# A change to a kernel

A Trainium2 kernel in raw Bass. Each change is traced through the code before it is run; then its result is given, and at the end why.

## The inputs

From the reference program:

~~~python
kernel_name = 'mk_flamingo_gated_d1_seqx_r4_68bb3c'
~~~

The reference program's inputs, by name, type and shape:

~~~text
x: float32 [16, 112, 512]
ctx_512: float32 [16, 375, 128]
g_xattn: float32 [1]
g_ffn: float32 [1]
L0_xattn_Wq: float32 [2048, 512]
L0_xattn_w_kc_q: float32 [16, 128, 384]
L0_xattn_w_kc_kv: float32 [16, 128, 128]
L0_xattn_W_qr: float32 [16, 384, 64]
L0_xattn_W_kr: float32 [16, 128, 64]
L0_xattn_Wo: float32 [512, 2048]
L0_ffn_gate_w: float32 [64, 512]
L0_ffn_gu_w: float32 [64, 256, 512]
L0_ffn_dp_w: float32 [64, 512, 128]
L0_ffn_sh_gate_w: float32 [128, 512]
L0_ffn_sh_up_w: float32 [128, 512]
L0_ffn_sh_down_w: float32 [512, 128]
L0_ffn_sh_gate1_w: float32 [1, 512]
~~~

## The kernel

This version passes the check below. Parts that the changes do not touch are left out, as marked.

~~~python
from contextlib import ExitStack
import numpy as np
import concourse.bass as bass
from concourse import mybir
F32 = mybir.dt.float32
F32R = mybir.dt.float32r
I32 = mybir.dt.int32
U32 = mybir.dt.uint32
ALU = mybir.AluOpType
ACT = mybir.ActivationFunctionType
AX_X = mybir.AxisListType.X
B, S, C = 16, 112, 512
L, D = 375, 128
H, K, Q, R = 16, 128, 384, 64
E, I, TOP = 64, 128, 8
EPS = 1e-5
P = 128
CJ = C // P
QC = 3
# ... lines 20 to 23 left out
GB = 4
NG = B // GB
GT = GB * S
ROWS = H * S
RT = ROWS // P
# ... lines 29 to 73 left out
NBK = -(-RT // 4)
TB = 4
TURN_LAG, ATTEND_LAG = 4, 2
ROPE_STEPS = ("cos", "sin left", "sin right", "add", "high", "low")
# ... lines 78 to 84 stand in the diff
SCATTERS = {"scatter low": range(TOP // 2), "scatter high": range(TOP // 2, TOP),
            **{f"scatter {k}": range(k, k + 1) for k in range(TOP)}}
NR = 16
R_TOP, R_LEFT, R_MASK, R_CHOSEN, R_SHIFT, R_EACH, R_RANKED, R_POS, R_COUNT = 1, 3, 4, 5, 6, 7, 12, 15, 16
# ... lines 89 to 93 left out
NF, NO, NX, NW, NV, NP = 3, 4, 8, 2, 4, 4
V_LATE_WEIGHTS, V_LATE_TOKENS = range(NV, NV + 6), range(NV + 6, NV + 9)
V_LATE = range(NV, NV + 9)
LAST_RING = [h for h in range(H) if h not in V_LATE]
# ... lines 98 to 103 left out
def left_over(g):
    return [*range((g + 1) * GB - LEFT[g], (g + 1) * GB)]
def slots(g, i):
    at = START[LEFT[g]][i]
    whole = {"turn": at + 2, "router": at + 4, "choose": at + 5, "rank": at + 7, "place": at + 8}
    if g:
        whole.update({f"scatter {k}": at + 9 + k for k in range(TOP)})
    return {"stats": max(0, at - 2), "norm": max(1, at - 1), **(whole if i < GB - LEFT[g] else {})}
def between(g, slot):
    if g == 0:
        return []
    if g == 2 and slot in BEHIND_FILL_AT:
        n = BEHIND_FILL_AT.index(slot)
# ... lines 117 to 120 left out
def held(p):
    if p == NG:
        return [B - 3, B - 2]
# ... lines 124 to 131 stand in the diff
LATE = {HALF + 1: ("norm", FIRST_LATE), HALF + 2: ("turn", FIRST_LATE), HALF + 3: ("norm", FIRST_LATE + 1),
        HALF + 4: ("router", FIRST_LATE), HALF + 5: ("choose", FIRST_LATE), HALF + 6: ("norm", FIRST_LATE + 2),
        HALF + 7: ("rank", FIRST_LATE), HALF + 8: ("place", FIRST_LATE), HALF + 9: ("scatter low", FIRST_LATE),
        HALF + 11: ("scatter high", FIRST_LATE)}
LAST = B - 1
END = [(step, LAST) for step in ("keep", "stats", "norm", "turn", "router", "choose", "rank", "place", "order",
# ... lines 138 to 140 left out
def rope_done(m):
    return ROPES * (m // QC) + (2, 4, 7)[m % QC]
def scaled_by(n):
    g, t = n // (GB * RT), n % (GB * RT) + 2
    if g == NG - 1 and HALF <= t:
        if n % 2 and t - HALF in POOL_FREE:
# ... lines 147 to 150 left out
for _n in range(B * RT):
    SCALED[_n] = scaled_by(_n), sum(scaled_by(m) == scaled_by(_n) for m in range(_n + 1))
def route_banks(b):
    if b == LAST:
# ... lines 155 to 163 stand in the diff
    return min(TB * blk + TB - 1, RT - 1)
def attend_at(t):
    i = t - TURN_LAG - ATTEND_LAG
# ... lines 167 to 169 left out
    return (b, tile // TB) if tile % TB == TB - 1 or tile == RT - 1 else None
# ... lines 171 to 177 left out
def rows_put(x):
    return sum(TILES[y][1] for y in range(x % NY, x + 1, NY))
def build(nc, a, out):
    with ExitStack() as ctx:
        def kept(name, shape, dt=F32):
            return ctx.enter_context(nc.sbuf_tensor(name, shape, dt))
        def sem(name):
            return ctx.enter_context(nc.semaphore(name))
        bank = [ctx.enter_context(nc.psum_tensor(f"bank{i}", [P, 512], F32)) for i in range(8)]
# ... lines 187 to 199 left out
        before = kept("before", [S, S])
# ... lines 201 to 220 left out
        tanh_g = kept("tanh_g", [P, 2])
# ... lines 222 to 228 left out
        def sb(name, shape, dt=F32):
            return att_ctx.enter_context(nc.sbuf_tensor(name, shape, dt))
        with ExitStack() as late_ctx:
            v_late = [[late_ctx.enter_context(nc.sbuf_tensor(f"v_late{h}{p}", [D, C], F32R)) for p in "hl"]
# ... lines 233 to 242 left out
        v_w = [[sb(f"v_w{i}{p}", [D, C], F32R) for p in "hl"] for i in range(2)]
# ... lines 244 to 246 left out
        with ExitStack() as late_ctx:
            v_late += [[late_ctx.enter_context(nc.sbuf_tensor(f"v_late{h}{p}", [D, C], F32R)) for p in "hl"]
# ... lines 249 to 256 left out
        row_max = sb("row_max", [P, NP])
# ... lines 258 to 273 left out
        with ExitStack() as turn_ctx:
            def turn_sb(name, shape, dt=F32):
                return turn_ctx.enter_context(nc.sbuf_tensor(name, shape, dt))
# ... lines 277 to 280 left out
        prob = [sb(f"prob{i}", [P, L]) for i in range(NP)]
        prob_t = [[sb(f"prob_t{i}{p}", [LP, LJ, TB * P], F32R) for p in "hl"] for i in range(2)]
        q_t = [sb(f"q_t{p}", [D, GB, H, S], F32R) for p in "hl"]
        def q_rows(part, b, at, width):
            return q_t[part][:, b % GB, :, :].rearrange("d h s -> d (h s)")[:, at:at + width]
        att_ctx.close()
        with ExitStack() as expert_ctx:
            def expert_sb(name, shape, dt=F32):
                return expert_ctx.enter_context(nc.sbuf_tensor(name, shape, dt))
# ... lines 290 to 331 left out
        s_v_late = sem("s_v_late")
# ... lines 333 to 338 left out
        s_vl = [sem(f"s_vl{i}") for i in range(NV)]
# ... lines 340 to 345 left out
        s_ql, s_rope, s_radd = sem("s_ql"), sem("s_rope"), sem("s_radd")
        s_qd, s_qd_hi, s_qd_lo = sem("s_qd"), sem("s_qd_hi"), sem("s_qd_lo")
        s_krope, s_kt, s_kt_hi, s_kt_lo = sem("s_krope"), sem("s_kt"), sem("s_kt_hi"), sem("s_kt_lo")
        s_score, s_max, s_exp, s_inv = sem("s_score"), sem("s_max"), sem("s_exp"), sem("s_inv")
        s_scaled = {who: sem(f"s_scaled_{who}") for who in ("act", "pool", "dve")}
# ... lines 351 to 356 stand in the diff
        s_base_st = [sem(f"s_base_st{i}") for i in range(2)]
        s_slots = [sem(f"s_slots{i}") for i in range(NROWS + 2)]
        s_blank = sem("s_blank")
# ... lines 360 to 370 left out
        lp = {n: sem(f"s_loop_{n}") for n in ("load", "found", "own", "next", "to", "rows", "turn", "turned",
                                              "gu", "tanh", "half", "inner", "down", "y", "stored")}
        s_loop_put = sem("s_loop_put_dma")
        s_sh_tr, s_sh_out, s_sh_tanh, s_sh_wt, s_sh_v, s_sh_w = s_qp, s_qd, s_hk_hi, s_qd_hi, s_hk_lo, s_qd_lo
        s_p_pair, s_p_add, s_p_sum, s_base_in = s_radd, s_xlow, s_x2, s_zero
        s_p_out, p_out_from = s_x[:NC], 16 * B // NX
        def wait_attention_over(eng):
            eng.wait_ge(s_route, NR * B)
# ... lines 379 to 397 left out
        def sync(sp):
# ... lines 399 to 434 left out
            def reload_wcq(n):
                if H <= n < NQ:
                    sp.wait_ge(s_ql, QC * (n - 1))
# ... lines 438 to 464 left out
            def store_v(h):
                sp.wait_ge(s_v_lo, h + 1)
                for p in range(2):
                    sp.dma_start(v_dram[h, p], v_w[h % 2][p][:].bitcast(F32)).then_inc(s_v_st[h % 2], 16)
            def load_v(n):
                if n < NG * H + len(LAST_RING):
                    h = n % H if n < NG * H else LAST_RING[n - NG * H]
                    if n >= NV:
                        sp.wait_ge(s_o, n - NV + 1)
# ... lines 474 to 477 left out
                    for p in range(2):
                        sp.dma_start(v_w[n % NV][p][:].bitcast(F32), v_dram[h, p]).then_inc(s_vl[n % NV], 16)
            def load_v_late():
# ... lines 481 to 485 left out
                for h in V_LATE:
                    for p in range(2):
                        sp.dma_start(v_late[h - V_LATE[0]][p][:].bitcast(F32), v_dram[h, p]).then_inc(s_v_late, 16)
# ... lines 489 to 495 left out
            def load_early():
                sp.wait_ge(s_o, NG * H)
# ... lines 498 to 504 left out
            def finish(step, b):
                if step == "norm":
                    sp.wait_ge(s_nm2, b + 1)
                    i = row_buffer(b)
                    sp.dma_start(xn2_dram[b * S:(b + 1) * S, :], rows[i][:, 0:C]).then_inc(s_xn2_st[i], 16)
                    sp.dma_start(base[b * S:(b + 1) * S, :], x_sb[b % NX][:]).then_inc(s_base_st[b // GB % 2], 16)
# ... lines 511 to 638 left out
            def load_parts(i):
                if i >= NC:
                    sp.wait_ge(s_p_pair, QC * NQ + i - NC + 1)
# ... lines 642 to 652 left out
        def tensor(pe):
            def products(out_ap, weights, moving, first, last):
                (wh, wl), (mh, ml) = weights, moving
                pe.matmul(out_ap, wh, mh, start=first, stop=False)
                pe.matmul(out_ap, wh, ml, start=False, stop=False)
                return pe.matmul(out_ap, wl, mh, start=False, stop=last)
            def turn_x(b):
                pe.wait_ge(s_nm1, b + 1)
                if b >= GB:
# ... lines 662 to 664 left out
                    if b % GB == 0 and b > GB:
                        pe.wait_ge(s_route, NR * (b - GB - LEFT[b // GB - 2]))
# ... lines 667 to 670 left out
            def turn_context(b):
# ... lines 672 to 678 left out
                elif b == B - GB + 1:
                    pe.wait_ge(s_route, NR * (B - GB - LEFT[NG - 2]))
# ... lines 681 to 685 left out
            def project(g, h):
# ... lines 687 to 691 left out
                    pe.wait_ge(s_wq_lo, n + 1)
                if h:
                    pe.wait_ge(s_hk_lo, n)
# ... lines 695 to 703 stand in the diff
                m.then_inc(s_qp, 1)
            def latent(g, h):
                n = g * H + h
# ... lines 707 to 709 left out
                    pe.wait_ge(s_wcq_hi, n + 1)
                    pe.wait_ge(s_wcq_lo, n + 1)
                pe.wait_ge(s_hk_lo, n + 1)
# ... lines 713 to 718 stand in the diff
                        pe.wait_ge(s_rope, rope_done(m - 4))
                    products(bank[1 + m % 4][0:QW, 0:GT], [w[:, c * QW:(c + 1) * QW] for w in wcq_s[n % 2]],
                             [x[:] for x in q_hk[h % 2]], True, True).then_inc(s_ql, 1)
            def fold_m(h):
# ... lines 723 to 725 left out
                for c in range(QC):
# ... lines 727 to 736 left out
            def to_context(g, h):
# ... lines 738 to 742 left out
                if h:
                    pe.wait_ge(s_qd_lo, n)
                for c in range(QC):
                    pe.wait_ge(s_radd, QC * n + c + 1)
                    m = pe.matmul(bank[5][:, 0:GT], m_w[n % NW][:, c, :], q_rope[h % 2][:, c, :],
                                  start=(c == 0), stop=(c == QC - 1))
                m.then_inc(s_qd, 1)
            def score_tile(g, b, t):
# ... lines 751 to 761 stand in the diff
                bk = 3 + n % 2
                who, value = SCALED[n]
                pe.wait_ge(s_scaled[who], value)
                if n >= 2:
                    pe.wait_ge(s_pt_lo, n - 1)
                if n == (B - GB) * RT + HALF - TURN_LAG:
                    pe.wait_ge(s_x2, B - GB + 1)
                    pe.wait_ge(s_x2t, B - GB)
                for j in range(LJ):
                    m = pe.transpose(bank[bk][0:LP, j * P:(j + 1) * P], prob[n % NP][:, j * LP:(j + 1) * LP], ident[:])
                m.then_inc(s_pt, 1)
            def attend(g, b, blk):
                n, width = b * NBK + blk, min(TB, RT - TB * blk) * P
                bk = 5 + n % 2
                pe.wait_ge(s_pt_lo, b * RT + block_end(blk) + 1)
                if blk == 0:
# ... lines 778 to 783 stand in the diff
                    pe.wait_ge(s_x2, B - 1)
                for j in range(LJ):
# ... lines 786 to 820 stand in the diff
                        pe.wait_ge(s_kt_lo, B)
                        pe.wait_ge(s_route, NR * b)
                    elif b in left_over(b // GB) or b > B - GB:
                        pe.wait_ge(s_x2t, b)
                    elif b < B - GB:
                        pe.wait_ge(s_route, NR * (b - 1) + R_RANKED)
                    for j in range(CJ):
                        m = pe.transpose(bank[turned][:, j * S:(j + 1) * S], rows[row_buffer(b)][:, j * P:(j + 1) * P],
                                         ident[0:S, 0:S])
                    m.then_inc(s_x2tr, 1)
                if step == "router":
                    pe.wait_ge(s_x2t, b + 1)
                    if 0 < b < B - GB and b not in left_over(b // GB):
                        pe.wait_ge(s_route, NR * (b - 1) + R_MASK)
                    if b in left_over(NG - 2):
                        pe.wait_ge(s_kt_lo, B)
                    for j in range(CJ):
                        m = pe.matmul(bank[logits][0:S, 0:E], xn2_t[:, j, :], token_w[:, j, 0:E],
# ... lines 839 to 844 stand in the diff
                if step == "order":
                    pe.wait_ge(s_route, NR * b + R_COUNT)
                    pe.matmul(bank[6][0:E, 0:P], count[:], ones[:], start=True, stop=True)
                    pe.matmul(bank[6][0:E, P:P + E], ones[:, 0:E], count[:], start=True, stop=True).then_inc(s_total, 1)
                    pe.wait_ge(s_ranked, 5)
                    pe.matmul(bank[7][:, 0:E], number[:], at_place[:], start=True, stop=True)
                    pe.matmul(bank[7][:, E:2 * E], total[:], at_place[:], start=True, stop=True).then_inc(s_total, 1)
# ... lines 852 to 854 left out
            for g in range(NG):
                for h in range(H + 2):
# ... lines 857 to 860 left out
                    if 1 <= h <= H:
                        latent(g, h - 1)
                    if g == 0 and h == CONTEXT_AT:
# ... lines 864 to 869 stand in the diff
                        fold_v(h - FOLD_AT)
                    for step, b in between(g, 2 * h + 1):
                        finish(step, b)
# ... lines 873 to 882 stand in the diff
                        turn_tile(g * GB + (t - TURN_LAG) // RT, (t - TURN_LAG) % RT)
# ... lines 884 to 896 stand in the diff
                size, tiles = TILES[x]
                pe.wait_ge(s_xg[x % NXE], 16 * (x // NXE + 1))
                for t in range(tiles):
# ... lines 900 to 933 left out
            def body(eng, r, x):
# ... lines 935 to 937 left out
                m.then_inc(lp["turn"], 1)
# ... lines 939 to 983 left out
        def vector(dve):
# ... lines 985 to 1003 left out
            def turn_context(b):
                high, low = kv_t[b % 2]
                dve.wait_ge(s_kt_hi, b + 1)
                dve.tensor_tensor(low[:, 0:L], bank[7][:, 0:L], high[:, 0:L], ALU.subtract).then_inc(s_kt_lo, 1)
# ... lines 1008 to 1019 left out
            def latent(n):
                rope, half = q_rope[n % 2], QW // 2
                for c in range(QC):
# ... lines 1023 to 1029 left out
                    if n >= 1:
                        dve.wait_ge(s_radd, QC * (n - 1) + other + 1)
                    src = bank[1 + m % 4][:, 0:GT].rearrange("p (b s) -> p b s", b=GB)
                    dve.tensor_tensor(rope[:, c, :].rearrange("p (b s) -> p b s", b=GB), src,
                                      cos_q[:, c, :].unsqueeze(1).to_broadcast([QW, GB, S]), ALU.mult).then_inc(s_rope, 1)
                    for at, to, size in ((0, 0, QW),) if c < 2 else ((0, half, half), (half, 0, half)):
                        table = sin_q[at:at + size, other, :].unsqueeze(1).to_broadcast([size, GB, S])
                        dve.tensor_tensor(q_sin[to:to + size, other, :].rearrange("p (b s) -> p b s", b=GB),
                                          src[at:at + size], table, ALU.mult).then_inc(s_rope, 1)
            def to_context(n):
                h = n % H
                dve.wait_ge(s_qd_hi, n + 1)
                dve.tensor_tensor(q_t[1][:, :, h, :], bank[5][:, 0:GT].rearrange("p (b s) -> p b s", b=GB),
                                  q_t[0][:, :, h, :], ALU.subtract).then_inc(s_qd_lo, 1)
            def score_tile(n):
                i = n % NP
# ... lines 1046 to 1052 stand in the diff
                if n >= NP:
                    who, value = SCALED[n - NP]
                    dve.wait_ge(s_scaled[who], value)
                dve.reciprocal(row_inv[:, i:i + 1], row_sum[:, i:i + 1]).then_inc(s_inv, 1)
            def normalise(n):
                i = n % NP
                if SCALED[n][0] == "dve":
                    dve.wait_ge(s_inv, n + 1)
                    dve.tensor_scalar(prob[i][:], prob[i][:], row_inv[:, i:i + 1], None, ALU.mult)\
                       .then_inc(s_scaled["dve"], 1)
            def split_low(b, t):
                n = b * RT + t
                high, low = (p[:, :, (t % TB) * P:(t % TB + 1) * P] for p in prob_t[(b * NBK + t // TB) % 2])
                dve.wait_ge(s_pt_hi, n + 1)
                dve.tensor_tensor(low, bank[3 + n % 2][0:LP, 0:LJ * P].rearrange("p (j r) -> p j r", j=LJ), high,
                                  ALU.subtract).then_inc(s_pt_lo, 1)
            def keep_context(b, blk):
                n, width = b * NBK + blk, min(TB, RT - TB * blk) * P
                dve.wait_ge(s_ctx_hi, n + 1)
                dve.tensor_tensor(q_rows(1, b, blk * TB * P, width), bank[5 + n % 2][:, 0:width],
                                  q_rows(0, b, blk * TB * P, width), ALU.subtract).then_inc(s_ctx_lo, 1)
            def stats_x2(b):
                st = ln_stats[b % GB]
                dve.wait_ge(s_x2, b + 1)
                if b >= GB:
                    dve.wait_ge(s_nm2, b - GB + 1)
                dve.bn_stats(st[:, 0:6], x_sb[b % NX][:]).then_inc(s_bn2, 1)
# ... lines 1080 to 1086 stand in the diff
                    if p == NG - 1:
# ... lines 1088 to 1096 stand in the diff
                row = rows[row_buffer(b)]
                dve.wait_ge(s_token, b + 1)
                if b:
                    dve.wait_ge(s_route, at)
                dve.max(top[:], lg).then_inc(s_route, 1)
                dve.wait_ge(s_route, at + R_TOP)
                dve.max_index(top_i[:], top[:], lg).then_inc(s_route, 1)
                dve.match_replace(out=left[:], in_to_replace=top[:], in_values=lg, imm_value=-3.4028235e38)\
                   .then_inc(s_route, 1)
                dve.wait_ge(s_route, at + R_LEFT)
                dve.tensor_tensor(mask[:], left[:], lg, ALU.not_equal).then_inc(s_route, 1)
                dve.tensor_copy(row[:, ID_AT:W_AT].rearrange("s (a k) -> s a k", a=2),
                                top_i[:].unsqueeze(1).to_broadcast([S, 2, TOP])).then_inc(s_route, 1)
                dve.tensor_scalar(small[:, 0:1], top[:, 0:1], -1.0, None, ALU.mult).then_inc(s_route, 1)
                dve.wait_ge(s_route, at + R_CHOSEN)
                each = [S, TOP, E]
                dve.tensor_tensor(scratch_e[:], expert[:].unsqueeze(1).to_broadcast(each),
                                  row[:, ID_AT:ID_AT + TOP].unsqueeze(2).to_broadcast(each), ALU.is_equal).then_inc(s_route, 1)
                dve.wait_ge(s_weigh, b + 1)
                dve.reciprocal(small[:, 2:3], small[:, 1:2]).then_inc(s_route, 1)
                dve.wait_ge(s_route, at + R_EACH + 1)
                dve.tensor_tensor(small[:, 3:4], small[:, 2:3], tanh_g[0:S, 1:2], ALU.mult).then_inc(s_route, 1)
                dve.wait_ge(s_route, at + R_EACH + 2)
                dve.tensor_scalar(row[:, W_AT:TO_AT], raised[:], small[:, 3:4], None, ALU.mult).then_inc(s_route, 1)
                dve.tensor_scalar(row[:, TO_AT:RW], own_row[:], float(b * S * KY), None, ALU.add).then_inc(s_route, 1)
            def put_in_place(b):
                at, ranks = NR * b, bank[route_banks(b)[2]][0:S, 0:E]
                dve.wait_ge(s_rank, b + 1)
                dve.tensor_tensor(rank_sb[:], ranks, expert_entries[:], ALU.add).then_inc(s_route, 1)
                dve.wait_ge(s_route, at + R_RANKED)
                dve.tensor_tensor(scratch_e[:], scratch_e[:], rank_sb[:].unsqueeze(1).to_broadcast([S, TOP, E]), ALU.mult)\
                   .then_inc(s_route, 1)
                dve.wait_ge(s_route, at + R_RANKED + 1)
                dve.tensor_reduce(place[:], scratch_e[:], AX_X, ALU.add).then_inc(s_route, 1)
                dve.wait_ge(s_route, at + R_RANKED + 2)
                dve.tensor_copy(pos_i[row_buffer(b)][:], place[:]).then_inc(s_route, 1)
                dve.tensor_tensor(count[:], count[:], mask[:], ALU.add).then_inc(s_route, 1)
            def finish(step, b):
                if step == "keep":
                    keep_x2(b)
                if step == "stats":
                    stats_x2(b)
                if step == "norm":
                    st = ln_stats[b % GB]
                    i, earlier = row_buffer(b), row_before(b)
                    if earlier is not None:
                        dve.wait_ge(s_x2tr, earlier + 1)
                        dve.wait_ge(s_xn2_st[i], 16 * row_uses(earlier))
                        dve.wait_ge(s_slots[i], 16 * TOP * row_uses(earlier))
                    dve.wait_ge(s_rs2, 2 * (b + 1))
                    dve.tensor_scalar(rows[i][:, 0:C], x_sb[b % NX][:], st[:, 6:7], st[:, 0:1], ALU.subtract, ALU.mult)\
                       .then_inc(s_nm2, 1)
                if step == "choose":
                    choose(b)
                if step == "place":
                    put_in_place(b)
                if step == "order":
                    dve.wait_ge(s_total, 1)
                    dve.tensor_copy(total[:], bank[6][0:E, 0:P]).then_inc(s_ranked, 1)
                    dve.tensor_tensor(key_own[:], bank[6][0:E, 0:1], lower_own[:], ALU.add).then_inc(s_ranked, 1)
                    dve.tensor_tensor(key[:], bank[6][0:E, P:P + E], lower_first[:], ALU.add).then_inc(s_ranked, 1)
                    dve.wait_ge(s_ranked, 3)
                    dve.tensor_scalar(left[0:E, :], key[:], key_own[:], 0.0, ALU.is_gt, ALU.add, accum_out=place_of[:])\
                       .then_inc(s_ranked, 1)
                    dve.wait_ge(s_ranked, 4)
                    dve.tensor_scalar(at_place[:], expert[0:E, :], place_of[:], None, ALU.is_equal).then_inc(s_ranked, 1)
                    dve.wait_ge(s_total, 2)
                    dve.tensor_copy(order[:], bank[7][0:1, 0:E]).then_inc(s_order, 1)
                    dve.tensor_copy(order_f[:], bank[7][:, 0:E]).then_inc(s_order, 1)
            dve.wait_ge(s_first, 32)
            for part in (*kv_t[0], *kv_t[1]):
                dve.tensor_scalar(part[:, L:L + 1], ident[:, 0:1], 0.0, None, ALU.mult).then_inc(s_pad, 1)
# ... lines 1169 to 1177 left out
            for g in range(NG):
                for h in range(H + 2):
# ... lines 1180 to 1185 left out
                    if 1 <= h <= H:
                        latent(g * H + h - 1)
                    if g == 0 and h == CONTEXT_AT:
# ... lines 1189 to 1194 stand in the diff
                        finish(step, b)
                if g == 0:
                    fold_v(H - 1)
                    dve.wait_ge(s_late, LATE_LOADED)
                for t in range(GB * RT + ALL_LAGS):
# ... lines 1200 to 1206 stand in the diff
                            choose(b)
                            put_in_place(b)
                        project_out(NG - 1)
                    if g == NG - 1 and LATE.get(t):
                        finish(*LATE.get(t))
                    if attend_at(t - 1):
                        b, blk = attend_at(t - 1)
                        keep_context(g * GB + b, blk)
                    if 0 <= t - 2 < GB * RT:
                        normalise(n - 2)
                    if 0 <= t - TURN_LAG < GB * RT:
                        split_low(g * GB + (t - TURN_LAG) // RT, (t - TURN_LAG) % RT)
# ... lines 1219 to 1237 left out
            dve.tensor_scalar(excess[:], excess[:], (TR - 1) / 2, 1.0 / TR, ALU.add, ALU.mult).then_inc(s_rounds, 1)
            dve.wait_ge(s_rounds, 2)
            dve.tensor_reduce(most[:, 0:1], excess[:], AX_X, ALU.max).then_inc(s_rounds, 1)
            dve.wait_ge(s_rounds, 3)
            dve.tensor_scalar(most[:, 1:2], most[:, 0:1], ROUND, -ROUND, ALU.add, ALU.add).then_inc(s_rounds, 1)
# ... lines 1243 to 1246 left out
            def turn(x):
# ... lines 1248 to 1261 left out
            def inner(x):
# ... lines 1263 to 1270 left out
                dve.scalar_tensor_tensor(both, half, 0.5, bank[4][:, 0:cap], ALU.mult, ALU.mult).then_inc(s_inner, 1)
# ... lines 1272 to 1277 left out
            def find_own(x):
# ... lines 1279 to 1287 left out
                dve.scalar_tensor_tensor(found[0:size, 0:n, :], row[:, :, ID_AT:W_AT], order_f[0:size, x:x + 1],
                                         row[:, :, W_AT:RW], ALU.is_equal, ALU.mult).then_inc(s_own, 1)
# ... lines 1290 to 1300 left out
            dve.tensor_scalar(l_room, bank[7][0:1, E:2 * E], float(-TR), 0.0, ALU.add, ALU.max).then_inc(s_rounds, 1)
            dve.tensor_scalar(l_first, bank[7][0:1, 0:E], float(SPAN), None, ALU.mult).then_inc(s_rounds, 1)
# ... lines 1303 to 1305 left out
            dve.tensor_tensor(starts[:], l_at, l_first, ALU.add).then_inc(s_rounds, 1)
# ... lines 1307 to 1313 left out
            def body(eng, r, x):
                row, at_x = x_g[0][0:TR, 0, :], bass.ds(x, 1)
                take(eng, "load", 32)
                eng.scalar_tensor_tensor(found[0:TR, 0, :], row[:, ID_AT:W_AT], order_f[0:TR, at_x], row[:, W_AT:RW],
                                         ALU.is_equal, ALU.mult).then_inc(lp["found"], 1)
# ... lines 1319 to 1322 left out
                eng.tensor_tensor(l_to[:], l_own[:, 1:2], spare[0:TR, 3 * NY:], ALU.max).then_inc(lp["to"], 1)
# ... lines 1324 to 1326 left out
                eng.tensor_tensor(starts[:, at_x], l_at[:, at_x], l_first[:, at_x], ALU.add).then_inc(lp["to"], 1)
                take(eng, "to", 2)
                eng.nop().then_inc(lp["rows"], 1)
                take(eng, "tanh")
                eng.scalar_tensor_tensor(e_half[0][:, 0:TR], e_tanh[0][:, 0:TR], 1.0, bank[2][:, 0:TR], ALU.add,
                                         ALU.mult).then_inc(lp["half"], 1)
                take(eng, "half")
                eng.scalar_tensor_tensor(e_inner[0][:, 0:TR], e_half[0][:, 0:TR], 0.5, bank[3][:, 0:TR], ALU.mult,
                                         ALU.mult).then_inc(lp["inner"], 1)
            behind_loop(dve, body)
            def shared_product(i):
# ... lines 1338 to 1342 left out
                dve.scalar_tensor_tensor(sh_v[i % 2][:], sh_t[i % 2][:], 1.0, gate, ALU.add, ALU.mult).then_inc(s_sh_v, 1)
# ... lines 1344 to 1348 left out
            def add_six(i):
                k = p_in[i % NC]
                dve.wait_ge(s_p_in[i % NC], 16 * (i // NC + 1))
                dve.tensor_tensor(k[:, 0:4, :], k[:, 0:4, :], k[:, 4:8, :], ALU.add).then_inc(s_p_add, 1)
                dve.wait_ge(s_p_add, B + 2 * i + 1)
                dve.tensor_tensor(k[:, 0:2, :], k[:, 0:2, :], k[:, 2:4, :], ALU.add).then_inc(s_p_add, 1)
            def add_base(i):
                o = p_sum[i % NC]
                dve.wait_ge(s_p_pair, QC * NQ + i + 1)
                dve.wait_ge(s_sh_out, NQ + i + 1)
                dve.tensor_tensor(o[:], o[:], bank[5 + i % 3][:], ALU.add).then_inc(s_p_sum, 1)
            AHEAD = 2
            dve.tensor_scalar(tanh_quarter[:], tanh_g[:, 1:2], 0.25, None, ALU.mult).then_inc(s_pad, 1)
# ... lines 1362 to 1369 left out
        def scalar(act):
# ... lines 1371 to 1376 left out
            def high_context(b):
                act.wait_ge(s_krope, 6 * b + 4)
                if b >= 2:
                    act.wait_ge(s_ctx, NBK * (b - 1))
                act.activation(kv_r[b % 2][0][:], kv_full[:], ACT.Copy).then_inc(s_krope, 1)
            def turn_context(b):
# ... lines 1383 to 1385 left out
                act.activation(kv_t[b % 2][0][:, 0:L], bank[7][:, 0:L], ACT.Copy).then_inc(s_kt_hi, 1)
# ... lines 1387 to 1393 left out
            def split_wcq(n):
                if n < H:
                    act.wait_ge(s_wcq_ld[n % NW], 16 * (n // NW + 1))
                    if n >= 2:
                        act.wait_ge(s_ql, QC * (n - 1))
                        act.wait_ge(s_wcq_st[n % 2], 32 * (n // 2))
                    act.activation(wcq_s[n % 2][0][:], wcq[n % NW][:], ACT.Copy).then_inc(s_wcq_hi, 1)
            def project(n):
                act.wait_ge(s_qp, n + 1)
                if n >= 2:
                    act.wait_ge(s_ql, QC * (n - 1))
                act.activation(q_hk[n % 2][0][:], bank[0][:, 0:GT], ACT.Copy).then_inc(s_hk_hi, 1)
            def to_context(n):
                g, h = divmod(n, H)
                act.wait_ge(s_qd, n + 1)
                if h == 0 and g:
                    act.wait_ge(s_o, g * H)
                act.activation(q_t[0][:, :, h, :], bank[5][:, 0:GT].rearrange("p (b s) -> p b s", b=GB), ACT.Copy)\
                   .then_inc(s_qd_hi, 1)
            def fold_m(h):
# ... lines 1414 to 1417 left out
                act.activation(m_w[h % NW][:], bank[6][0:QW, 0:QC * D].rearrange("p (c d) -> p c d", d=D), ACT.Copy)\
                   .then_inc(s_m_copy, 1)
            def exponentials(n):
                i = n % NP
                act.wait_ge(s_max, n + 1)
# ... lines 1423 to 1429 stand in the diff
                if SCALED[n][0] == "act":
                    act.wait_ge(s_inv, n + 1)
                    act.activation(prob[i][:], prob[i][:], ACT.Copy, scale=row_inv[:, i:i + 1])\
                       .then_inc(s_scaled["act"], 1)
            def split_high(b, t):
                n, blk = b * RT + t, b * NBK + t // TB
                act.wait_ge(s_pt, n + 1)
                if blk >= 2:
                    act.wait_ge(s_ctx, blk - 1)
                act.activation(prob_t[blk % 2][0][:, :, (t % TB) * P:(t % TB + 1) * P],
                               bank[3 + n % 2][0:LP, 0:LJ * P].rearrange("p (j r) -> p j r", j=LJ), ACT.Copy)\
                   .then_inc(s_pt_hi, 1)
            def keep_context(b, blk):
                n, width = b * NBK + blk, min(TB, RT - TB * blk) * P
                act.wait_ge(s_ctx, n + 1)
                act.activation(q_rows(0, b, blk * TB * P, width), bank[5 + n % 2][:, 0:width], ACT.Copy)\
                   .then_inc(s_ctx_hi, 1)
            def fold_v(h):
# ... lines 1448 to 1450 left out
                act.activation(v_w[h % 2][0][:], bank[7][:], ACT.Copy).then_inc(s_v_hi, 1)
            def finish(step, b):
                if step == "turn":
                    act.wait_ge(s_x2tr, b + 1)
                    if b:
                        act.wait_ge(s_token, b)
                    act.activation(xn2_t[:], bank[route_banks(b)[0]][:, 0:CJ * S].rearrange("p (j s) -> p j s", j=CJ),
                                   ACT.Copy).then_inc(s_x2t, 1)
                if step == "choose":
                    act.wait_ge(s_route, NR * b + R_SHIFT)
                    act.activation(raised[:], top[:], ACT.Exp, bias=small[:, 0:1], accum_out=small[:, 1:2])\
                       .then_inc(s_weigh, 1)
# ... lines 1463 to 1465 left out
            for g in range(NG):
                for h in range(H + 2):
# ... lines 1468 to 1473 left out
                    if g == 0 and h == CONTEXT_AT - 1:
                        high_context(0)
                    if g == 0 and h == CONTEXT_AT:
# ... lines 1477 to 1482 stand in the diff
                        fold_v(h - FOLD_AT)
                    for step, b in between(g, 2 * h + 1):
                        finish(step, b)
                if g == 0:
                    act.wait_ge(s_late, LATE_LOADED)
                    act.activation(tanh_g[:], gates[:], ACT.Tanh).then_inc(s_tanh, 1)
                for t in range(GB * RT + ALL_LAGS):
                    n = g * GB * RT + t
                    if g == NG - 1 and t == HALF:
                        for b in held(NG - 1):
                            finish("turn", b)
                            finish("choose", b)
                    if g == NG - 1 and LATE.get(t):
                        finish(*LATE.get(t))
                    if attend_at(t - 1):
                        b, blk = attend_at(t - 1)
# ... lines 1499 to 1505 stand in the diff
                    if t < GB * RT:
                        b, i = g * GB + t // RT, t % RT
                        if i == 7 and b + GB < B:
                            turn_x(b + GB)
                        if ROPE_AT.get(i) == "high" and b + 1 < B:
# ... lines 1511 to 1513 left out
                for b in held(g if g < NG - 1 else NG):
                    finish("turn", b)
                    finish("choose", b)
            for step, b in END:
                finish(step, b)
            act.wait_ge(s_route, NR * B)
            def turn(x):
# ... lines 1521 to 1596 left out
        def gpsimd(pool):
            def spread(st, s_bn, s_rs, b):
                pool.wait_ge(s_bn, 2 * (b + 1))
                pool.tensor_scalar(st[:, 0:1], st[:, 7:8], EPS, None, ALU.add).then_inc(s_rs, 1)
# ... lines 1601 to 1607 left out
            def rope_context(b, step):
                hd = D // 2
                if step == "cos":
# ... lines 1611 to 1616 left out
                    pool.tensor_tensor(kv_full[:], kv_raw[:], cos_k[:], ALU.mult).then_inc(s_krope, 1)
                if step == "sin left":
                    pool.tensor_tensor(kv_tmp[:, :, 0:hd], kv_raw[:, :, hd:D], sin_k[:, :, 0:hd], ALU.mult).then_inc(s_krope, 1)
                if step == "sin right":
                    pool.tensor_tensor(kv_tmp[:, :, hd:D], kv_raw[:, :, 0:hd], sin_k[:, :, hd:D], ALU.mult).then_inc(s_krope, 1)
                if step == "add":
                    pool.wait_ge(s_krope, 6 * b + 3)
                    pool.tensor_tensor(kv_full[:], kv_full[:], kv_tmp[:], ALU.add).then_inc(s_krope, 1)
# ... lines 1625 to 1628 left out
            def latent(n):
                o = q_rope[n % 2]
                for c in range(QC):
                    pool.wait_ge(s_rope, ROPES * n + (4, 4, 7)[c])
                    pool.tensor_tensor(o[:, c, :], o[:, c, :], q_sin[:, c, :], ALU.add).then_inc(s_radd, 1)
# ... lines 1634 to 1639 left out
            def project_out(p):
                if p == NG - 1:
                    for b in PASSES[p]:
                        spread(ln_stats[b % GB], s_bn2, s_rs2, b)
            def finish(step, b):
                if step == "stats":
                    spread(ln_stats[b % GB], s_bn2, s_rs2, b)
                for k in SCATTERS.get(step, ()):
                    i = row_buffer(b)
                    if k % (TOP // 2) == 0:
                        pool.wait_ge(s_route, NR * b + R_POS)
                        pool.wait_ge(s_zero, 16 * E)
                    pool.indirect_dma_start(slot_rows, bass.IndirectOffsetOnAxis(ap=pos_i[i][:, k:k + 1], axis=0),
                                            rows[i][:], None).then_inc(s_slots[i], 16)
# ... lines 1654 to 1712 left out
            def body(eng, r, x):
# ... lines 1714 to 1717 left out
                eng.nop().then_inc(lp["stored"], 1)
            behind_loop(pool, body)
            for i in range(CT):
# ... lines 1721 to 1724 left out
                pool.tensor_tensor(p_sum[i % NC][:], k[:, 0, :], k[:, 1, :], ALU.add).then_inc(s_p_pair, 1)
# ... lines 1726 to 1764 left out
~~~

## The check

Each version is built for the chip and then run in the instruction-level simulator with its race detector on. The run must end, and the outputs must be finite and agree with the reference within bounds. A version can fail by a data race, a semaphore race, a deadlock, NaN or inf, wrong values, a read of memory that it has not written, or a refusal by the build. The simulator fills memory that was never written with NaN and refuses most reads of bytes that still belong to an earlier tile. The race detector takes semaphore waits and drains, with what follows from them, as order. Queue order serves between TensorE's matmuls and transposes, except in the row-tile case below; on another engine it does not order a compute instruction's write after an earlier compute instruction's read, whatever the distance. It also counts as data races, when nothing orders them, two engines on one PSUM bank and 32-partition quadrant, reads included; two matmuls from different row tiles of one tiling mode into one bank and quadrant; and two Pool instructions in which different Q7 cores both read or both write the same 16 partitions, the cores being counted from each operand's start partition. A wait on an engine's compute instruction covers its earlier compute instructions. Most reads of SBUF or PSUM bytes last written under another tensor's name are refused, padding included.

## Change 1, to the kernel above

~~~diff
--- before.py
+++ after.py
@@ -78,7 +78,11 @@
 ROPE_AT = {5 + n: step for n, step in enumerate(ROPE_STEPS)}
 ALL_LAGS = TURN_LAG + ATTEND_LAG + 1
 HALF = (GB - 1) * RT + ALL_LAGS
+EARLY_SCORES = 3
+OUT_BANK = (7, 0, 1, 2)
+EARLY_HEADS = ({1: (0,), 3: (1,)}, {1: (0, 1), 3: (2, 3)})
 PASSES = [tuple(range(g * GB, (g + 1) * GB)) for g in range(NG - 1)] + [(B - 4, B - 3, B - 2), (B - 1,)]
+LAST_OF_PASS = [batches[-1] for batches in PASSES]
 STORE_LAG = 4
 LEFT = (2, 2, 1, 0)
 START = {2: (0, 12, 20, 28), 1: (0, 9, 18, 28)}
@@ -124,8 +128,8 @@
     return left_over(p - 1) if p else []
 def beside(p, h):
     at = {NG - 1: ({"turn": 0, "router": 2, "rank": 6},),
-          NG: ({"turn": 0, "router": 1, "rank": 5}, {"turn": 3, "router": 6, "rank": 11})}.get(
-              p, ({"turn": 0, "router": 1, "rank": 3}, {"turn": 2, "router": 4, "rank": 7}))
+          NG: ({"turn": 4, "router": 5, "rank": 9}, {"turn": 7, "router": 10, "rank": 15})}.get(
+              p, ({"turn": 2, "router": 3, "rank": 5}, {"turn": 4, "router": 6, "rank": 9}))
     return [(step, b) for b, heads in zip(held(p), at) for step, head in heads.items() if head == h]
 LATE_LOADED = 16 * 13
 FIRST_LATE = B - GB
@@ -155,9 +159,21 @@
         return 4, 5, 3
     if b in left_over(NG - 2):
         return 3, 7, 7
-    if b in left_over(b // GB) or b in held(NG):
+    if b in held(NG):
         return 0, 1 + b % 2, 3
+    if b in left_over(b // GB):
+        return 3, 5 + b % 2, 4
     return 7, 7 if b >= B - GB else 6, 7
+def out_bank(b):
+    return OUT_BANK[b % GB] if b < B - GB else 4 + b % GB
+def score_bank(n):
+    return n % (GB * RT) % 3
+def blocks_for(h):
+    return ((h + 1) * S - 1) // (TB * P) + 1
+def heads_in(t):
+    return min(H, (t * P + P - 1) // S + 1)
+def early_heads(g, t):
+    return EARLY_HEADS[g == NG - 1].get(t - GB * RT, ())
 def x_bank(b):
     return 4 + b if b < GB else 7
 def block_end(blk):
@@ -351,6 +367,7 @@
         s_pt, s_pt_hi, s_pt_lo = sem("s_pt"), sem("s_pt_hi"), sem("s_pt_lo")
         s_ctx, s_ctx_hi, s_ctx_lo = sem("s_ctx"), sem("s_ctx_hi"), sem("s_ctx_lo")
         s_v_hi, s_v_lo, s_o, s_x2 = sem("s_v_hi"), sem("s_v_lo"), sem("s_o"), sem("s_x2_made")
+        s_out = sem("s_out")
         s_x2tr, s_x2t, s_route = sem("s_x2tr"), sem("s_x2t"), sem("s_route")
         s_token, s_rank, s_weigh = sem("s_token"), sem("s_rank"), sem("s_weigh")
         s_xn2_st = [sem(f"s_xn2_st{i}") for i in range(NROWS + 2)]
@@ -695,9 +712,7 @@
                 else:
                     pe.wait_ge(s_xlow, (g + 1) * GB)
                     if g:
-                        pe.wait_ge(s_exp, g * GB * RT)
-                    if g >= 2:
-                        pe.wait_ge(s_route, NR * (g - 1) * GB)
+                        pe.wait_ge(s_x2, (g - 1) * GB + OUT_BANK.index(0) + 1)
                 for j in range(CJ):
                     m = products(bank[0][:, 0:GT], [w[:, j, :] for w in wq_s[n % 2]],
                                  [x[:, j, :, :].rearrange("p b s -> p (b s)") for x in xn_t], j == 0, j == CJ - 1)
@@ -713,6 +728,8 @@
                 if h == 0 and g:
                     pe.wait_ge(s_pt_lo, g * GB * RT)
                     pe.wait_ge(s_x2, g * GB)
+                    if g >= 2:
+                        pe.wait_ge(s_route, NR * (g - 1) * GB)
                 for c in range(QC):
                     m = QC * n + c
                     if m >= 4:
@@ -751,11 +768,14 @@
                 n = b * RT + t
                 if t == 0:
                     pe.wait_ge(s_kt_lo, b + 1)
-                    if b % GB == 0:
-                        pe.wait_ge(s_qd_lo, (g + 1) * H)
-                if n >= 3:
+                if b % GB == 0:
+                    pe.wait_ge(s_qd_lo, g * H + heads_in(t))
+                if b % GB == 0 and t < EARLY_SCORES:
+                    if t:
+                        pe.wait_ge(s_rope, rope_done(QC * (g + 1) * H - 5 + t))
+                else:
                     pe.wait_ge(s_exp, n - 2)
-                products(bank[n % 3][:, 0:L + 1], [q_rows(p, b, t * P, P) for p in range(2)],
+                products(bank[score_bank(n)][:, 0:L + 1], [q_rows(p, b, t * P, P) for p in range(2)],
                          [k[:] for k in kv_t[b % 2]], True, True).then_inc(s_score, 1)
             def turn_tile(b, t):
                 n = b * RT + t
@@ -778,6 +798,8 @@
                     pe.wait_ge(s_krope, 6 * (b + 1))
                 if n >= 2:
                     pe.wait_ge(s_ctx_lo, n - 1)
+                if b % GB == 0 and blk == 0:
+                    pe.wait_ge(s_qd_lo, (g + 1) * H)
                 if b % GB == 0 and blk == 0 and g:
                     pe.wait_ge(s_route, NR * (g * GB - LEFT[g - 1]))
                 if n == (B - 1) * NBK:
@@ -786,35 +808,43 @@
                     m = products(bank[bk][:, 0:width], [k[:, j, :] for k in kv_r[b % 2]],
                                  [p[:, j, 0:width] for p in prob_t[n % 2]], j == 0, j == LJ - 1)
                 m.then_inc(s_ctx, 1)
-            def project_out(p):
+            def out_head(p, h):
                 batches = PASSES[p]
-                pe.wait_ge(s_ctx_lo, NBK * (batches[-1] + 1))
-                if p < NG - 1:
-                    pe.wait_ge(s_pt_lo, RT * (batches[-1] + 1))
+                if p == NG - 1:
+                    if h == 0:
+                        pe.wait_ge(s_ctx_lo, NBK * (batches[-1] + 1))
+                        pe.wait_ge(s_pt_lo, RT * batches[0] + HALF - TURN_LAG)
+                else:
+                    pe.wait_ge(s_ctx_lo, NBK * batches[-1] + blocks_for(h))
+                if p < NG - 1 and h == 0:
+                    pe.wait_ge(s_exp, RT * (batches[-1] + 1))
                     pe.wait_ge(s_kt_lo, batches[-1] + 2)
                     pe.wait_ge(s_xlow, batches[-1] + GB + 1)
-                elif p == NG - 1:
-                    pe.wait_ge(s_pt_lo, RT * batches[0] + HALF - TURN_LAG)
+                if p == NG and h == 0:
+                    pe.wait_ge(s_exp, RT * B)
+                    pe.wait_ge(s_route, NR * (B - GB + 1))
+                for step, b in beside(p, h):
+                    finish(step, b)
+                if p == NG and h in V_LATE:
+                    pe.wait_ge(s_v_late, 32 * len(V_LATE))
+                    v_h = v_late[h - V_LATE[0]]
                 else:
-                    pe.wait_ge(s_route, NR * (B - GB + 1))
-                for h in range(H):
-                    for step, b in beside(p, h):
-                        finish(step, b)
-                    if p == NG and h in V_LATE:
-                        pe.wait_ge(s_v_late, 32 * len(V_LATE))
-                        v_h = v_late[h - V_LATE[0]]
-                    else:
-                        n = p * H + h if p < NG else p * H + LAST_RING.index(h)
-                        pe.wait_ge(s_vl[n % NV], 32 * (n // NV + 1))
-                        v_h = v_w[n % NV]
-                    for b in batches:
-                        m = products(bank[4 + b % GB][0:S, :], [q[:, b % GB, h, :] for q in q_t],
-                                     [v[:] for v in v_h], h == 0, h == H - 1)
-                    m.then_inc(s_o, 1)
+                    n = p * H + h if p < NG else p * H + LAST_RING.index(h)
+                    pe.wait_ge(s_vl[n % NV], 32 * (n // NV + 1))
+                    v_h = v_w[n % NV]
+                for b in batches:
+                    m = products(bank[out_bank(b)][0:S, :], [q[:, b % GB, h, :] for q in q_t],
+                                 [v[:] for v in v_h], h == 0, h == H - 1)
+                    if h == H - 1 and b != batches[-1]:
+                        m.then_inc(s_out, 1)
+                m.then_inc(s_o, 1)
             def finish(step, b):
                 turned, logits, ranks = route_banks(b)
                 if step == "turn":
                     pe.wait_ge(s_nm2, b + 1)
+                    if b in left_over(b // GB) and b < B - GB - LEFT[NG - 2]:
+                        pe.wait_ge(s_pt_lo, RT * (b // GB + 2) * GB)
+                        pe.wait_ge(s_ctx_lo, NBK * (b // GB + 2) * GB)
                     if b % GB == 0 and b < B - GB:
                         pe.wait_ge(s_x2, b + GB)
                     elif b == B - GB:
@@ -839,6 +869,8 @@
                                       start=(j == 0), stop=(j == CJ - 1))
                     m.then_inc(s_token, 1)
                 if step == "rank":
+                    if b == held(NG)[0]:
+                        pe.wait_ge(s_pt_lo, RT * B)
                     pe.wait_ge(s_route, NR * b + R_MASK)
                     pe.matmul(bank[ranks][0:S, 0:E], before[:], mask[:], start=True, stop=False)
                     pe.matmul(bank[ranks][0:S, 0:E], ones[:, 0:S], count[:], start=False, stop=True).then_inc(s_rank, 1)
@@ -864,6 +896,8 @@
                         turn_context(0)
                     for step, b in between(g, 2 * h):
                         finish(step, b)
+                    for t in {H: (0,), H + 1: (1, 2)}.get(h, ()):
+                        score_tile(g, g * GB, t)
                     if h >= 2:
                         to_context(g, h - 2)
                     if g == 0 and h >= FOLD_AT:
@@ -873,10 +907,11 @@
                 if g == 0:
                     pe.wait_ge(s_late, LATE_LOADED)
                 for t in range(GB * RT + ALL_LAGS):
-                    if t < GB * RT:
+                    if EARLY_SCORES <= t < GB * RT:
                         score_tile(g, g * GB + t // RT, t % RT)
                     if g == NG - 1 and t == HALF:
-                        project_out(NG - 1)
+                        for h in range(H):
+                            out_head(NG - 1, h)
                     if g == NG - 1 and LATE.get(t):
                         finish(*LATE.get(t))
                     if 0 <= t - TURN_LAG < GB * RT:
@@ -884,13 +919,16 @@
                     if attend_at(t):
                         b, blk = attend_at(t)
                         attend(g, g * GB + b, blk)
+                    for h in early_heads(g, t):
+                        out_head(g if g < NG - 1 else NG, h)
                     if t < GB * RT:
                         b, i = g * GB + t // RT, t % RT
                         if i == 7 and b + GB < B:
                             turn_x(b + GB)
                         if i == 11 and b + 1 < B:
                             turn_context(b + 1)
-                project_out(g if g < NG - 1 else NG)
+                for h in range(max(h for heads in EARLY_HEADS[g == NG - 1].values() for h in heads) + 1, H):
+                    out_head(g if g < NG - 1 else NG, h)
             for step, b in END:
                 finish(step, b)
             def turn(x):
@@ -1046,7 +1084,7 @@
                 dve.wait_ge(s_score, n + 1)
                 if n >= NP:
                     dve.wait_ge(s_exp, n - NP + 1)
-                dve.tensor_reduce(row_max[:, i:i + 1], bank[n % 3][:, 0:L], AX_X, ALU.max, negate=True).then_inc(s_max, 1)
+                dve.tensor_reduce(row_max[:, i:i + 1], bank[score_bank(n)][:, 0:L], AX_X, ALU.max, negate=True).then_inc(s_max, 1)
             def reciprocals(n):
                 i = n % NP
                 dve.wait_ge(s_exp, n + 1)
@@ -1080,7 +1118,6 @@
                 dve.wait_ge(s_bn2, 2 * b + 1)
                 dve.bn_aggr(st[:, 6:8], st[:, 0:6]).then_inc(s_bn2, 1)
             def project_out(p):
-                dve.wait_ge(s_o, (p + 1) * H)
                 for b in PASSES[p]:
                     if b != LAST:
                         keep_x2(b)
@@ -1088,9 +1125,13 @@
                         stats_x2(b)
             def keep_x2(b):
                 x = x_sb[b % NX]
+                if b in LAST_OF_PASS:
+                    dve.wait_ge(s_o, (LAST_OF_PASS.index(b) + 1) * H)
+                else:
+                    dve.wait_ge(s_out, b + 1 - sum(last < b for last in LAST_OF_PASS))
                 if b == 0:
                     dve.wait_ge(s_tanh, 1)
-                dve.scalar_tensor_tensor(x[:], bank[4 + b % GB][0:S, :], tanh_g[0:S, 0:1], x[:], ALU.mult, ALU.add)\
+                dve.scalar_tensor_tensor(x[:], bank[out_bank(b)][0:S, :], tanh_g[0:S, 0:1], x[:], ALU.mult, ALU.add)\
                    .then_inc(s_x2, 1)
             def choose(b):
                 at, lg = NR * b, bank[route_banks(b)[1]][0:S, 0:E]
@@ -1189,6 +1230,9 @@
                         turn_context(0)
                     for step, b in between(g, 2 * h):
                         finish(step, b)
+                    if h == H + 1:
+                        for t in range(EARLY_SCORES):
+                            score_tile(g * GB * RT + t)
                     if h >= 2:
                         to_context(g * H + h - 2)
                     for step, b in between(g, 2 * h + 1):
@@ -1200,7 +1244,7 @@
                     n = g * GB * RT + t
                     if 0 <= t - 2 < GB * RT:
                         reciprocals(n - 2)
-                    if t < GB * RT:
+                    if EARLY_SCORES <= t < GB * RT:
                         score_tile(n)
                     if g == NG - 1 and t == HALF:
                         for b in held(NG - 1):
@@ -1423,7 +1467,7 @@
                 if n >= NP:
                     act.wait_ge(s_pt, n - NP + 1)
                     act.wait_ge(s_inv, n - NP + 1)
-                act.activation(prob[i][:], bank[n % 3][:, 0:L], ACT.Exp, bias=row_max[:, i:i + 1],
+                act.activation(prob[i][:], bank[score_bank(n)][:, 0:L], ACT.Exp, bias=row_max[:, i:i + 1],
                                accum_out=row_sum[:, i:i + 1]).then_inc(s_exp, 1)
             def normalise(n):
                 i = n % NP
@@ -1477,6 +1521,9 @@
                         turn_context(0)
                     for step, b in between(g, 2 * h):
                         finish(step, b)
+                    if h == H + 1:
+                        for t in range(EARLY_SCORES):
+                            exponentials(g * GB * RT + t)
                     if h >= 2:
                         to_context(g * H + h - 2)
                     if g == 0 and h >= FOLD_AT:
@@ -1499,7 +1546,7 @@
                         keep_context(g * GB + b, blk)
                     if 0 <= t - TURN_LAG < GB * RT:
                         split_high(g * GB + (t - TURN_LAG) // RT, (t - TURN_LAG) % RT)
-                    if 0 <= t - 1 < GB * RT:
+                    if EARLY_SCORES <= t - 1 < GB * RT:
                         exponentials(n - 1)
                     if 0 <= t - 2 < GB * RT:
                         normalise(n - 2)
~~~

### Trace

1. The hunks, in order.
 - Constants: `EARLY_SCORES = 3`, `OUT_BANK = (7, 0, 1, 2)`, `EARLY_HEADS`, `LAST_OF_PASS`.
 - `beside`: later heads for turn, router and rank. `route_banks`: left-over batches move to (3, 5 + b % 2, 4).
 - New helpers `out_bank`, `score_bank` (modulo 3 within a group), `blocks_for`, `heads_in`, `early_heads`. New semaphore `s_out`.
 - PE `project` h = 0: the `s_exp` and `s_route` waits become `s_x2 >= (g-1)*GB+2`; `s_route` moves to `latent`.
 - PE `score_tile`: tiles 0 to 2 are issued in the projection loop. `attend` gains a `s_qd_lo` wait.
 - PE `out_head` replaces `project_out`, with early heads inside the tile loop. `finish` gains waits.
 - DVE: score reductions move early, and `keep_x2` waits per batch. ACT: exponentials move early.

2. Sizes: S = 112, H = 16, ROWS = 1792, RT = 14, GB = 4, so 56 tiles per group. NBK = 4, ALL_LAGS = 7, HALF = 49. The tile loop runs t = 0..62. PASSES are (0..3), (4..7), (8..11), (12,13,14), (15,). LAST_OF_PASS = [3,7,11,14,15].

3. `s_out` counts: full passes increment it for three batches, pass 3 for 12 and 13, pass 4 for none. For b = 4 the wait is 4+1-1 = 4, the fourth increment. For b = 12 it is 13-3 = 10, after nine earlier ones; b = 13 needs 11. For b = 14 `s_o >= 64`, for b = 15 `s_o >= 80`. All are met exactly, and one PE instruction's wait covers earlier ones.

4. Early scores on PE: h = 16 emits tile 0 after `latent(g, 15)`, before `to_context(g, 14)`. It waits `s_qd_lo >= g*16 + heads_in(0)`: min(16, 127//112+1) = 2. t = 1: 255//112+1 = 3; t = 2: 383//112+1 = 4. Those heads' contexts were issued at h = 2 to 5, so no cycle arises.

5. Banks of the early scores: tile 0 in bank 0, 1 in bank 1, 2 in bank 2. Bank 0 was last written by `project(g, 15)` at h = 15 and is read by ACT's high copy and DVE's low subtraction; `latent(g,15)` waits `s_hk_lo >= n+1`, which follows both. Bank 1 holds products with m % 4 = 0, bank 2 those with m % 4 = 1. With M = 48(g+1), the last four m are M-4 (bank 1), M-3 (bank 2), M-2 (bank 3), M-1 (bank 4). For t = 1 `rope_done(M-4)` and for t = 2 `rope_done(M-3)`: the argument is 48(g+1)-5+t. The assignment matches.

6. Does `rope_done` cover all bank readers? M-4 has c = 2 of head 14 (47-3 = 44, 44 % 3 = 2), giving ROPES*n+7, the final one. M-3 has c = 0, giving 2. All bank readers are the DVE multiplies, so these waits close it.

7. DVE order: at h = 17 it runs `latent(g*16+15)`, then `score_tile` 0..2, then `to_context(15)`. PE at h = 17 issues score tiles 1 and 2 before `to_context(g, 15)`. At h = 16 PE `to_context(14)` waits `s_qd_lo >= n`, DVE's `to_context(13)` at its h = 15. Tile 1 needs `rope_done(M-4)`, DVE's h = 15. Tile 2 needs `rope_done(M-3)`, in DVE's `latent` of head 15 at h = 17, ahead of its score reductions. ACT at h = 17 waits `s_max`, then does its `to_context(15)`. ACT's exponentials depend on DVE's reductions, and those only on PE scores and `s_exp` of n-4, the previous group. No cycle.

8. Ring buffers prob and row_max at group start: `n >= NP` waits `s_pt >= n-3` and `s_inv >= n-3`. For n = 56, s_pt 53 is met by the previous tile loop. For `score_tile` on DVE, `s_exp >= 53` is likewise met. NP = 4 > 3, so three early tiles need nothing of the current group.

9. Tile 3 onward: bank `n % 56 % 3`. Tile 3 uses bank 0 and waits `s_exp >= n-2`, that is tiles through n-3. For b % GB != 0 at t < 3 the else branch applies. The last of a group, tile 55, uses bank 1; 54 bank 0; 53 bank 2.

10. K side: tile 0 waits `s_kt_lo >= b+1` for b = g*4. For g ≥ 1, `turn_context(b+1)` at i = 11 of the previous batch issued it in the previous tile loop, and bank 7 is its workspace.

11. Bank 7 is now also `out_bank(4g)`. `out_head(p,0)` waits `s_kt_lo >= batches[-1]+2`; the turn of 4(g+1) was issued at local t = 53. It also waits `s_xlow >= batches[-1]+GB+1` = 8 for p = 0, covering turn_x(4..7) on bank 7. For p = 2: `s_kt_lo >= 13`, `s_xlow >= 16`. Both are attainable.

12. When does head 0 run? `EARLY_HEADS[0]` has t-56 = 1 → t = 57 and t = 59. It waits `s_exp >= RT*4`; exponential of tile 55 is done at ACT t = 56. The context wait: NBK*3+blocks_for(0) = 12+1 = 13; block 0 of batch 3 ends at tile 42+3 = 45, attended at t = 51, kept on DVE at t = 52. Head 1: 223//512+1 = 1. Fine. But heads for batches 0..2 are covered. Loop heads from 2 on run after.

13. `blocks_for(15)` = 1791//512+1 = 4. Heads 4 (559//512+1 = 2) follow the same rule.

14. Are the banks 7, 0, 1, 2 free of other users while PE early heads run? Tail turn_tile uses 3/4, attend 5/6. turn_x and turn_context stop at t < 56. Step "finish" in `beside` for p = 1 is held(1) = left_over(0) = [2, 3]; turn at head 2 in bank 3, logits 5 + b % 2, ranks 4, after the loop. Its new waits: `s_pt_lo >= RT*(0+2)*4 = 112` and `s_ctx_lo >= NBK*8 = 32`, exactly the end of group 1. Left_over(1) = [6, 7] gives 168 and 48. The condition b < 12-1 = 11 is true for both.

15. Second left-over turn in bank 3: b = 3 at head 4, after batch 2's router at 3. The turn for b = 3 takes the branch `b in left_over`: `s_x2t >= b`, so ACT's copy out of bank 3 is done. Ranks: b = 2 in bank 4 at head 5, b = 3 at 9. The router for b = 3 uses bank 6, b = 2 bank 5, so separate; xn2_t is rewritten only after `s_token >= b`. Mask and count order: rank of 2 at head 5 precedes router of 3 at head 6; DVE `choose(3)` waits `s_route >= at`.

16. Left-over banks versus the next group's users. Group 2 at project uses bank 5 for to_context and bank 6 for nothing after group 0, latent banks 1 to 4. `latent` h = 0 for g ≥ 2 waits `s_route >= NR*(g-1)*GB` = 64 for g = 2: batches 0..3 complete, covering ranks in bank 4, logits 5 and 6. to_context follows latent in PE order, so bank 5 is covered. For g = 3: 128, batches 0..7, left-over 6 and 7. Closed.

17. Does DVE/ACT reach these before PE blocks? `held(g)` on ACT runs after the group tile loop, and the DVE's matching part lies at lines 1219 on, left out. The old wait `s_route >= NR*(g-1)*GB` sat in `project` and was satisfied, so the order of completion is unchanged.

18. project(g,0) writes bank 0: previous contents are out_bank of batch 4(g-1)+1. `s_x2 >= (g-1)*4+1+1` covers keep_x2 of that batch. Latent bank 1 and 2: `s_x2 >= g*GB`. The turn banks 3, 4: `s_pt_lo >= g*56`. Closed.

19. Bank 7 after the pass: turn and choose of non-left-over batches below 12 use (7, 6, 7). The turn of b % GB == 0 waits `s_x2 >= b+4`. Batches 4g+1 follow by s_route. turn_x(b) and turn_context in the next group are in PE order; `latent` h = 0 waits `s_x2 >= g*4` earlier. Bank 6 as logits: it was attend's second bank. The removed `s_pt_lo` and the narrowed `s_ctx_lo` matter here: head 15 waits `s_ctx_lo` for all 16 blocks of the group, and router is after that. Bank 5 for `to_context` is covered likewise.

20. q_t hazard: ACT `to_context` h = 0 waits `s_o >= g*H`. Early head reads of q_t need all heads written: attend's new `s_qd_lo` wait at block 0, since context rows are written over q rows. The first attend writes keep_context over q_t columns 0..511 of batch 4g, whose score reads were tiles 0..3. keep_context on ACT waits `s_ctx`, issued after those scores on PE. Closed.

21. The last group: left_over(2) = [11] keeps (3, 7, 7). `held(3)` = [11]; pass 3 uses bank 4 + b % GB at t = 49: banks 4, 5, 6, whereas score uses 0 to 2. Tile in flight: turn_tile n at t-4 = 45 uses bank 3; `s_pt_lo >= RT*12 + 45` covers earlier ones. `n == 42·...+HALF-TURN_LAG` waits `s_x2 >= 13`, which frees bank 4. Attend n = 60 uses bank 5 and waits `s_x2 >= 15`; attends at t = 51 onward include n = 60 (block 0 of batch 15). Block 61 on bank 6 follows.

22. Pass 4, batch 15: out bank is 4 + 3 = 7, early heads at t = 57 (0, 1) and t = 59 (2, 3). Bank 7 is also used by LATE steps: route_banks of 12..14. LATE reaches HALF+9 = 58 for scatter. Batch 12: not left-over, so (7, 7, 7). LATE has turn 12 at t = 51, router 53, rank 56, place 57. The wait `s_route >= NR*(B-GB+1) = 208` at PE t = 57 needs put_in_place(12), which DVE runs at its t = 57, in `finish(*LATE.get(t))`.

23. Is there a cycle at t = 57? PE at t = 57 blocks in out_head until DVE's `place` for 12. DVE at t = 57 first does `reciprocals(n-2)` with local 55, needing `s_exp` of tile 55, by ACT at t = 56. ACT at t = 56 needs `s_max` of tile 55 (DVE t = 55), and before it keep_context(55) and split_high for local 52, PE t = 56. DVE then places; `s_rank` was issued by PE at t = 56. Nothing needed from PE beyond, so it closes. `s_exp >= RT*B = 224` likewise. LATE "norm" 14 at t = 55 needs stats, and batch 11's turn, store and scatters.

24. Context wait for pass 4: NBK*15+blocks_for(0) = 61, block 0 of batch 15 kept at DVE local t = 52. Heads 2 and 3 at t = 59: blocks 1 (335, 447 both give 1). V ring: p*H + index for heads not late; V_LATE is 4..12, so heads 0..3 are indices 0..3, and `load_v` needs `s_o >= n-3`, met by pass 3. Closed. The SP queue: `load_v_late` and `load_early` keep waits such as `s_o >= NG*H`; V_LATE is first at head 4, after the loop.

25. held(4) = [13, 14]: banks (0, 1 + b % 2, 3): turn at heads 4 and 7. Bank 0 and 1, 2 need exponentials done: `s_exp >= 224` on head 0. Rank on bank 3: new `s_pt_lo >= RT*B` when b = 13. Batch 14's turn waits by `b > B-GB`: `s_x2t >= 14`. Rank of 13 at head 9, router of 14 at head 10, rank of 14 at 15. DVE choose(14) follows place(13). The bank-0 reuse is covered.

26. DVE in group-end pass: `keep_x2` for pass 0 now starts per batch, reading banks 7, 0, 1 after each batch's last matmul, while PE writes the next batch in another bank. Different banks, no conflict. ACT's `finish("turn")` for left-over batches reads bank 3.

27. Remaining question: early projection of group g+1 while DVE still keeps batches 2 and 3 in banks 1 and 2: PE writes only bank 0. DVE's own loop order places keep_x2 before the projection; the call lies in omitted lines, but `project_out` alone keeps its order. x_sb users are unchanged by count.

28. `beside` at p = 1, 2 shifts rank to head 9; every head lies in 0..15 and none in an early head, where bank 3 or 5 would still be busy. For p = 3, held [11] uses turn 0 in bank 3, logits 7, inside HALF, unchanged.

29. Weighed: the riskiest new access is the early score in bank 2 while DVE still ropes; `pe.wait_ge(s_rope, rope_done(QC * (g + 1) * H - 5 + t))` closes it. Next is `out_head` in bank 7 at t = 57, closed by `s_kt_lo`, `s_xlow` and `s_route`. No printed line fails; the forecast is a pass, with the omitted DVE tail as the residual risk.

Verdict before the run: it passes the check (chance of passing: 72 in 100).

### Result

The version passed the check. It also gave the right result on a Trainium2 chip.

## Why change 1 passed

A near version failed with a semaphore race:

~~~text
SemaphoreRace: PE (I-5149) increments semaphore 186:s_o from 15 to 16 and is not ordered after SP (I-558)'s wait for it >= 13, which can be met by PE (I-5106) (incremented it to 13) and also by this update: on hardware the wait may pass after either.
~~~

From that version to this one:

~~~diff
--- before.py
+++ after.py
@@ -83,4 +83,5 @@
 EARLY_HEADS = ({1: (0,), 3: (1,)}, {1: (0, 1), 3: (2, 3)})
 PASSES = [tuple(range(g * GB, (g + 1) * GB)) for g in range(NG - 1)] + [(B - 4, B - 3, B - 2), (B - 1,)]
+LAST_OF_PASS = [batches[-1] for batches in PASSES]
 STORE_LAG = 4
 LEFT = (2, 2, 1, 0)
@@ -128,5 +129,5 @@
 def beside(p, h):
     at = {NG - 1: ({"turn": 0, "router": 2, "rank": 6},),
-          NG: ({"turn": 0, "router": 1, "rank": 5}, {"turn": 3, "router": 6, "rank": 11})}.get(
+          NG: ({"turn": 4, "router": 5, "rank": 9}, {"turn": 7, "router": 10, "rank": 15})}.get(
               p, ({"turn": 2, "router": 3, "rank": 5}, {"turn": 4, "router": 6, "rank": 9}))
     return [(step, b) for b, heads in zip(held(p), at) for step, head in heads.items() if head == h]
@@ -835,10 +836,7 @@
                     m = products(bank[out_bank(b)][0:S, :], [q[:, b % GB, h, :] for q in q_t],
                                  [v[:] for v in v_h], h == 0, h == H - 1)
-                    if h == H - 1:
+                    if h == H - 1 and b != batches[-1]:
                         m.then_inc(s_out, 1)
-                if h == H - 1:
-                    pe.nop().then_inc(s_o, 1)
-                else:
-                    m.then_inc(s_o, 1)
+                m.then_inc(s_o, 1)
             def finish(step, b):
                 turned, logits, ranks = route_banks(b)
@@ -1128,5 +1126,8 @@
             def keep_x2(b):
                 x = x_sb[b % NX]
-                dve.wait_ge(s_out, b + 1)
+                if b in LAST_OF_PASS:
+                    dve.wait_ge(s_o, (LAST_OF_PASS.index(b) + 1) * H)
+                else:
+                    dve.wait_ge(s_out, b + 1 - sum(last < b for last in LAST_OF_PASS))
                 if b == 0:
                     dve.wait_ge(s_tanh, 1)
~~~

The easiest place to break was the end of each projection pass. `keep_x2` now needs a signal per batch, and `s_o` still paces the loads of the `v_w` ring.

In the near version head 15 put `s_out` on its last matmul and raised `s_o` with `pe.nop().then_inc(s_o, 1)`. The message has PE raising `s_o` from 15 to 16 (I-5149), not ordered after SP's wait for 13. In pass 0 the sixteenth increment is head 15's, hence that nop. SP's wait for 13 is `sp.wait_ge(s_o, n - NV + 1)` at n = 16: it refills slot 0, which head 12 reads. By the Trainium skill's PSUM page a nop runs on the sequencer, which waits only for earlier instructions to be dispatched. Its increment can therefore stand in for a matmul's and let the refill begin while head 12 still reads; that overwrite was not run.

Here `m.then_inc(s_o, 1)` sits on the last matmul of every head. The TensorE page says matmuls complete in program order, so the count cannot run ahead. The last batch of a pass skips `s_out`, and `keep_x2` waits there for `(LAST_OF_PASS.index(b) + 1) * H`. The rule that decides comes from the message together with the skill pages.

The trace in hindsight. The forecast was right. Step 3 came nearest: its `s_out` and `s_o` counts recount correctly, but it never asked which instruction carries the `s_o` increment, the point the near version failed on.
False: step 7, "at h = 17 it runs `latent(g*16+15)`": `if 1 <= h <= H` puts it at h = 16. Step 16, "bank 6 for nothing after group 0": `route_banks` gives routed batches logits in bank 6. Step 21, "uses bank 3": n = 168 + 45 = 213 is odd, so bank 4; its "42·..." is `(B - GB) * RT` = 168. Step 22, "LATE reaches HALF+9 = 58 for scatter": "scatter high" is at HALF + 11 = 60. Its bank 7 for "route_banks of 12..14" holds for batch 12 alone: 13 and 14 are in `held(NG)` and get banks 0 to 3. Step 20 gives the new `s_qd_lo` wait in `attend` the wrong reason: the waits in `score_tile` already cover the q rows of each block.
Steps 17 and 27 rested on left-out lines; the pass settles their order for the simulator, and the chip's result was right.

To carry over. When a change splits one completion signal into several, check that each increment rides on the instruction whose completion it reports, on a later compute instruction of that engine, or behind a wait or drain that covers it. On the tensor queue a nop's increment, with no covering wait or drain ahead of it, is not ordered behind the matmuls before it, so it can meet another engine's wait early.
